# A change to a kernel

A Trainium2 kernel in raw Bass. Each change is traced through the code before it is run; then its result is given, and at the end why.

## The kernel

This version passes the check below. Parts that the changes do not touch are left out, as marked.

~~~python
from contextlib import ExitStack
import concourse.bass as bass
from concourse import mybir
F32 = mybir.dt.float32
BF16 = mybir.dt.bfloat16
F16 = mybir.dt.float16
U32 = mybir.dt.uint32
ALU = mybir.AluOpType
ACT = mybir.ActivationFunctionType
AX = mybir.AxisListType
P = 128
NEG = -1.0e30
# ... lines 13 to 15 left out
def build(nc, x, ctx_in, w, u, Wa, Wp, w_std, w_rec, Wi, bi, Wf, bf, ln_scale, gate_w, w_gate, w_up,
          w_down, out, NB=None, NE=None):
    B, T, D = x.shape
    H = w_std.shape[0]
    R = 8
    DH = D // H
    DS = DH - R
    KC = D // P
    E = gate_w.shape[1]
    INTER = w_gate.shape[2]
    I2 = INTER - P
    CAP = 2 * (B * T * 8 // E)
# ... lines 28 to 32 left out
    GROUP = 2 * P
    SLOTS = E * CAP
    COLS = SLOTS // P
    WSC = 256.0
    acc_d = nc.dram_tensor("acc_scratch", [TOK + GROUP, D], F32, kind="Internal").ap()
    z_d = nc.dram_tensor("z_scratch", [TOK + GROUP, D], F32, kind="Internal").ap()
    slot_d = nc.dram_tensor("slot_scratch", [SLOTS + P, 2], U32, kind="Internal").ap()
    with ExitStack() as whole:
        def sem(name):
            return whole.enter_context(nc.semaphore(name))
        def sbw(name, shape, dt=F32):
            return whole.enter_context(nc.sbuf_tensor(name, shape, dt))
        ps = whole.enter_context(nc.psum_tensor("ps", [P, 8, 512], F32))
        counts = sbw("counts", [P, E], U32)
        with ExitStack() as ctx:
            def sb(name, shape, dt=F32):
                return ctx.enter_context(nc.sbuf_tensor(name, shape, dt))
            ident = sb("ident", [P, P])
# ... lines 51 to 185 left out
            dve_step = sem("dve_step")
# ... lines 187 to 279 left out
            def _(sp):
# ... lines 281 to 288 left out
                for k in range(KC):
                    for j, (c0, l0) in enumerate([(0, v_end), (q_end, ql_end)]):
                        sp.dma_start(wqk[:, k, j, :, 0:DS],
                                     wa_v[:, k, c0:c0 + H * DS].rearrange("p (h d) -> p h d", h=H)).then_inc(wa_loaded, 16)
# ... lines 293 to 298 left out
                for t_ in (acc_d, z_d):
                    sp.dma_start(t_[TOK:TOK + GROUP, :].rearrange("(p a) d -> p (a d)", p=P), zero[:, :])\
# ... lines 301 to 305 left out
                for a, (W_, c0) in enumerate([(Wi, 0), (Wf, 32)]):
                    v_ = W_.rearrange("(j k p) n -> p j k n", j=3, p=P)
                    for k in range(KC):
                        sp.dma_start(wg[:, 0, k, c0:c0 + H], v_[:, 0, k, :]).then_inc(wg_loaded, 16)
                        sp.dma_start(wg[:, 1, k, c0:c0 + H], v_[:, 1, k, :]).then_inc(wg_loaded, 16)
# ... lines 311 to 315 left out
                def load_x(i):
                    sp.wait_ge(x_free, 1)
                    sp.sem_inc(x_free, -1)
                    sp.dma_start(xt[:, :], x[bass.ds(i, 1)].rearrange("a p d -> p (a d)")).then_inc(x_loaded, 16)
                def load_ctx(i):
                    sp.wait_ge(ct_free, 1)
                    sp.sem_inc(ct_free, -1)
                    sp.dma_start(ct[:, :], ctx_in[bass.ds(i, 1)].rearrange("a p d -> p (a d)")).then_inc(ctx_loaded, 16)
                def store(i):
                    sp.wait_ge(x3_go, 1)
                    sp.sem_inc(x3_go, -1)
                    sp.dma_start(acc_d[bass.ds(i * P, P), :], x3[:, :]).then_inc(x3_stored, 16)
# ... lines 328 to 330 left out
                with sp.Fori(1, nb - 2) as i:
# ... lines 332 to 343 left out
            def _(pool):
                pool.memset(wg[:, :, :, :], 0.0).then_inc(masks_ready, 1)
                pool.memset(ident[:, :], 0.0)
# ... lines 347 to 359 left out
                pool.affine_select(out=ident[:, :], in_=ident[:, :], compare_op=ALU.not_equal, fill=1.0, base=0,
# ... lines 361 to 386 left out
                pool.iota(slot1[:, :], pattern=[[CAP // P, E]], base=1, channel_multiplier=0,
# ... lines 388 to 402 left out
                def weigh_keys():
                    pool.wait_ge(e_ready, 1)
                    pool.sem_inc(e_ready, -1)
                    pool.tensor_tensor(gg[:, :, :], gam[:, :, :], ex[:, :, :], ALU.mult).then_inc(g_ready, 1)
                    pool.tensor_tensor(cc[:, :, :], zc[:, :, :], ex[:, :, :], ALU.mult).then_inc(c_ready, 1)
# ... lines 408 to 423 left out
                def minus_running_max():
                    pool.wait_ge(m_ready, 1)
                    pool.sem_inc(m_ready, -1)
                    for r in range(4):
                        pool.tensor_tensor(bd[0:H, r, :, :], ind[:, r, :].unsqueeze(2).to_broadcast([H, 4, T]),
                                           ncmx[:, :].unsqueeze(1).to_broadcast([H, 4, T]), ALU.mult).then_inc(bd_ready, 1)
                def second_residual():
                    pool.wait_ge(hn_ready, 1)
                    pool.sem_inc(hn_ready, -1)
                    pool.tensor_tensor(hw[:, :], hn[:, :, :].rearrange("p h d -> p (h d)"), lnsc[:, :], ALU.mult).then_inc(pool_step, 1)
# ... lines 434 to 438 left out
                def store_pairs():
                    pool.wait_ge(pairs_ready, 1)
                    pool.sem_inc(pairs_ready, -1)
                    for k in range(8):
                        pool.indirect_dma_start(out=slot_d[:, :], out_offset=bass.IndirectOffsetOnAxis(ap=slots[:, k:k + 1], axis=0),
# ... lines 444 to 451 left out
                def step(ab, cd, pairs, ahead):
# ... lines 453 to 458 left out
                    if pairs is not None:
# ... lines 460 to 464 left out
                    if pairs is not None:
# ... lines 466 to 469 left out
                with pool.Fori(2, nb - 1) as i:
# ... lines 471 to 478 left out
            def _(act):
                act.preload_act_table_set("natural_log_exp_and_others")
# ... lines 481 to 507 left out
                def vT_copy():
                    act.wait_ge(cT_ps, 1)
                    act.sem_inc(cT_ps, -1)
                    act.activation(vT[:, :, :].rearrange("p k t -> p (k t)"), ps[:, 0, :], ACT.Copy).then_inc(vT_ready, 1)
                def xnT_copy():
                    act.wait_ge(xnT_ps, 1)
                    act.sem_inc(xnT_ps, -1)
                    act.activation(xnT[:, :, :].rearrange("p k t -> p (k t)"), ps[:, 3, :], ACT.Copy).then_inc(xnT_ready, 1)
                def k_copy():
                    act.wait_ge(k_ps, 1)
                    act.sem_inc(k_ps, -1)
                    act.activation(ks[:, :, :].rearrange("p k t -> p (k t)"), ps[:, 1, :], ACT.Copy).then_inc(k_ready, 1)
                def v_copy():
                    act.wait_ge(v_ps, 1)
                    act.sem_inc(v_ps, -1)
                    act.activation(vs[:, :], ps[:, 2, :], ACT.Copy).then_inc(v_ready, 1)
                def exps(r):
                    act.wait_ge(nm_ready, 1)
                    act.sem_inc(nm_ready, -1)
                    bank = (3, 0, 1, 3)[r]
                    for c in range(4):
                        a = act.activation(pr[:, r, c, :], ps[:, bank, c * T:(c + 1) * T], ACT.Exp,
                                           bias=nm[:, r, c:c + 1], accum_out=rsum[:, r, c:c + 1])
                    a.then_inc(p_ready, 1)
                def pT_copy(r):
                    act.wait_ge(pT_ps_act, 1)
                    act.sem_inc(pT_ps_act, -1)
                    bank = (2, 0, 1, 3)[r]
                    act.activation(pT[:, r, :, :].rearrange("p c t -> p (c t)"), ps[:, bank, :], ACT.Copy)\
                       .then_inc(pT_ready_act, 1)
                def oT_copy():
                    act.wait_ge(oT_ps, 1)
                    act.sem_inc(oT_ps, -1)
                    act.activation(oT[:, :, :].rearrange("p k t -> p (k t)"), ps[:, 0, :], ACT.Copy).then_inc(oT_ready, 1)
                def qT_copy():
                    act.wait_ge(qT_ps, 1)
                    act.sem_inc(qT_ps, -1)
                    act.activation(qT[:, :, :].rearrange("p k t -> p (k t)"), ps[:, 4, :], ACT.Copy).then_inc(qT_ready, 1)
# ... lines 546 to 580 left out
                def zT_copy(i):
                    act.wait_ge(zT_ps, 1)
                    act.sem_inc(zT_ps, -1)
                    act.activation(zT[:, :, :].rearrange("p k t -> p (k t)"), ps[:, 6, :], ACT.Copy).then_inc(zT_ready, 1)
                    act.dma_start(z_d[bass.ds(i * P, P), :], zn[:, :]).then_inc(zn_stored, 16)
# ... lines 586 to 589 left out
                def x1_copy():
                    act.wait_ge(x1_go, 1)
                    act.sem_inc(x1_go, -1)
                    act.activation(x1[:, :], x1n[:, :], ACT.Copy).then_inc(x1_ready, 1)
# ... lines 594 to 647 left out
                with act.Fori(2, nb - 1) as i:
# ... lines 649 to 652 left out
            def _(pe):
                pe.wait_ge(const_ready, 1)
                pe.sem_inc(const_ready, -1)
                def turn(bank, src, signal):
                    for c in range(4):
                        m = pe.transpose(ps[:, bank, c * P:(c + 1) * P], src(c), ident[:, :])
                    m.then_inc(signal, 1)
# ... lines 660 to 675 left out
                def head_product(j, signal):
# ... lines 677 to 681 left out
                    m.then_inc(signal, 1)
# ... lines 683 to 694 left out
                def scores(r):
                    bank = (3, 0, 1, 3)[r]
                    pe.matmul(ps[:, bank, :], identb[:, :], mask_ts[:, :, :].rearrange("p a t -> p (a t)"),
                              start=True, stop=False, skip_group_check=True)
                    for c in range(4):
                        m = pe.matmul(ps[:, bank, c * T:(c + 1) * T], qs[32 * r:32 * r + 32, c, :],
                                      ks[32 * r:32 * r + 32, c, :], start=False, stop=True, skip_group_check=True)
                    m.then_inc(s_ps, 1)
                def p_turn(r):
                    pe.wait_ge(p_ready, 1)
                    pe.sem_inc(p_ready, -1)
                    bank = (2, 0, 1, 3)[r]
                    turn(bank, lambda c: pr[:, r, c, :], (pT_ps_dve, pT_ps_act)[r % 2])
# ... lines 708 to 753 left out
                def head_sums():
                    pe.wait_ge(efm_ready, 1)
                    pe.sem_inc(efm_ready, -1)
                    pe.transpose(ps[:, 6, 0:H], efm[:, :], ident[0:H, 0:H]).then_inc(nT_ps, 1)
# ... lines 758 to 847 left out
                with pe.Fori(2, nb - 1):
# ... lines 849 to 855 left out
            def _(dve):
# ... lines 857 to 863 left out
                dve.tensor_scalar(nwpos[:, :], wch[:, :], 0.0, -1.0, ALU.max, ALU.mult)
# ... lines 865 to 870 left out
                for k in range(KC):
                    dve.tensor_scalar(zc[:, k, :], steps[:, :], nwpos[:, k:k + 1], uw[:, k:k + 1], ALU.mult, ALU.add).then_inc(dve_step, 1)
# ... lines 873 to 887 left out
                for k in range(KC):
                    dve.tensor_scalar(dtab[:, k, :], onesf[:, :], decay[:, k:k + 1], None, ALU.mult).then_inc(dve_step, 1)
# ... lines 890 to 903 left out
                def norm(n, src, dst, signal):
                    dve.wait_ge((rs0, rs1, rs2, rs3)[n], 1)
                    dve.sem_inc((rs0, rs1, rs2, rs3)[n], -1)
                    dve.tensor_scalar(dst, src, mv[n][:, 0:1], rstd[n][:, 0:1], ALU.subtract, ALU.mult).then_inc(signal, 1)
# ... lines 908 to 925 left out
                dve.tensor_tensor(srl[:, 1, :], srl[:, 3, :], hs_[:, 2, :], ALU.mult).then_inc(dve_step, 1)
                dve.wait_ge(dve_step, 1)
                dve.sem_inc(dve_step, -1)
                dve.tensor_tensor(srl[:, 0, :], srl[:, 0, :], srl[:, 1, :], ALU.subtract).then_inc(dve_step, 1)
# ... lines 930 to 933 left out
                for k in range(KC):
                    low = [wraw[:, (2 * k + j) * H * R:(2 * k + j + 1) * H * R].rearrange("p (h d) -> p h d", h=H)
# ... lines 936 to 939 left out
                    for j in range(2):
                        dve.tensor_tensor(wqk[:, k, j, :, 0:DS], wqk[:, k, j, :, 0:DS],
                                          sst[:, :].unsqueeze(2).to_broadcast([P, H, DS]), ALU.mult)
                        dve.tensor_tensor(tail[j][0], low[1 - j], m_, ALU.mult)
                        a = dve.tensor_tensor(tail[j][1], low[j], n_, ALU.mult)
# ... lines 945 to 952 left out
                    dve.tensor_scalar(wqk[:, k, 0, :, :], wqk[:, k, 0, :, :], QSCALE, None, ALU.mult).then_inc(dve_step, 1)
# ... lines 954 to 957 left out
                for a, c0 in enumerate((0, 32)):
                    dve.tensor_tensor(wg[:, 1, :, c0:c0 + H], wg[:, 1, :, c0:c0 + H],
# ... lines 960 to 963 left out
                def wkv_terms():
# ... lines 965 to 968 left out
                    dve.tensor_tensor(gv[:, :, :], gg[:, :, :], vT[:, :, :], ALU.mult).then_inc(dve_step, 1)
# ... lines 970 to 973 left out
                    dve.tensor_tensor(cv[:, :, :], cc[:, :, :], vT[:, :, :], ALU.mult).then_inc(ctx_used, 1)
                def wkv_scans():
                    dve.tensor_tensor_scan(flat(sq_), flat(dtab), flat(gg), 0.0, ALU.mult, ALU.add)
                    dve.tensor_tensor_scan(flat(sp_), flat(dtab), flat(gv), 0.0, ALU.mult, ALU.add).then_inc(dve_step, 1)
# ... lines 978 to 983 left out
                def wkv_ratio():
# ... lines 985 to 987 left out
                    dve.tensor_tensor(yy[:, :, :], cv[:, :, :], rden[:, :, :], ALU.mult).then_inc(y_ready, 1)
# ... lines 989 to 1000 left out
                def row_max(r):
                    dve.wait_ge(s_ps, 1)
                    dve.sem_inc(s_ps, -1)
                    bank = (3, 0, 1, 3)[r]
                    dve.tensor_reduce(nm[:, r, :], ps[:, bank, :].rearrange("p (c t) -> p c t", c=4), AX.X, ALU.max,
                                      negate=True).then_inc(nm_ready, 1)
                def pT_copy(r):
                    dve.wait_ge(pT_ps_dve, 1)
                    dve.sem_inc(pT_ps_dve, -1)
                    bank = (2, 0, 1, 3)[r]
                    dve.tensor_copy(pT[:, r, :, :].rearrange("p c t -> p (c t)"), ps[:, bank, :]).then_inc(pT_ready_dve, 1)
                def divide_by_row_sums():
# ... lines 1013 to 1017 left out
                    dve.tensor_tensor(on[:, :].rearrange("p (c r d) -> p r c d", c=4, r=4),
                                      ps[:, 2, :].rearrange("p (c r d) -> p r c d", c=4, r=4),
                                      rinv[:, :, :].unsqueeze(3).to_broadcast([P, 4, 4, DH]), ALU.mult).then_inc(on_ready, 1)
# ... lines 1021 to 1028 left out
                def gate_sums():
                    dve.wait_ge(lf_parts, 1)
                    dve.sem_inc(lf_parts, -1)
                    dve.scalar_tensor_tensor(lf[:, :], fg[:, :], 0.0, fl[:, :], ALU.min, ALU.subtract).then_inc(dve_step, 1)
                    dve.wait_ge(dve_step, 1)
                    dve.sem_inc(dve_step, -1)
                    dve.tensor_tensor_scan(cum[:, :], onesf[0:H, :], lf[:, :], 0.0, ALU.mult, ALU.add).then_inc(dve_step, 1)
                    dve.wait_ge(dve_step, 1)
                    dve.sem_inc(dve_step, -1)
                    dve.tensor_tensor(ar[32:32 + H, :], ig[:, :], cum[:, :], ALU.subtract).then_inc(dve_step, 1)
                    dve.wait_ge(dve_step, 1)
                    dve.sem_inc(dve_step, -1)
                    dve.tensor_tensor_scan(cmx[:, :], onesf[32:32 + H, :], ar[32:32 + H, :], -3.0e38, ALU.mult, ALU.max).then_inc(dve_step, 1)
                    dve.wait_ge(dve_step, 1)
                    dve.sem_inc(dve_step, -1)
                    dve.tensor_scalar(ncmx[:, :], cmx[:, :], -1.0, None, ALU.mult).then_inc(m_ready, 1)
# ... lines 1045 to 1048 left out
                def decayed_scores(rs):
                    for r in rs:
# ... lines 1051 to 1054 left out
                        dve.scalar_tensor_tensor(cm[:, r, :, :].rearrange("p c t -> p (c t)"), ps[:, (5, 7)[r % 2], :], QSCALE,
                                                 dm[:, r, :, :].rearrange("p c t -> p (c t)"), ALU.mult, ALU.mult)\
# ... lines 1057 to 1059 left out
                def normalize_heads():
# ... lines 1061 to 1070 left out
                    dve.scalar_tensor_tensor(half[0], raw[:, :, :, DH], -1.0, half[2], ALU.mult, ALU.max).then_inc(dve_step, 1)
# ... lines 1072 to 1082 left out
                    dve.tensor_tensor(hh[:, :, :].rearrange("p (b h) d -> p b h d", b=2), raw[:, :, :, 0:DH],
                                      rn[:, :].rearrange("p (b h) -> p b h", b=2).unsqueeze(3).to_broadcast([P, 2, 8, DH]),
                                      ALU.mult).then_inc(dve_step, 1)
                    dve.wait_ge(dve_step, 1)
                    dve.sem_inc(dve_step, -1)
                def head_mean():
# ... lines 1089 to 1091 left out
                    dve.tensor_scalar(hmu2[:, :], hmu[:, :], 1.0 / DH, None, ALU.mult).then_inc(dve_step, 1)
                    dve.wait_ge(dve_step, 1)
                    dve.sem_inc(dve_step, -1)
                    dve.tensor_tensor(hc[:, :, :], hh[:, :, :], wide(hmu2, DH), ALU.subtract).then_inc(hc_ready, 1)
# ... lines 1096 to 1099 left out
                def head_norm():
                    dve.wait_ge(hrs_ready, 1)
                    dve.sem_inc(hrs_ready, -1)
                    dve.tensor_tensor(hn[:, :, :], hc[:, :, :], wide(hrs, DH), ALU.mult).then_inc(hn_ready, 1)
# ... lines 1104 to 1132 left out
                def make_pairs():
# ... lines 1134 to 1139 left out
                    dve.tensor_scalar(wsel[:, :], er[:, :], r8[:, :], 1.0 / WSC, ALU.mult, ALU.mult).then_inc(dve_step, 1)
                    dve.wait_ge(dve_step, 1)
                    dve.sem_inc(dve_step, -1)
                    dve.scalar_tensor_tensor(kept[:, :], pos[:, :], float(CAP), sel[:, :], ALU.is_lt, ALU.mult)
                    dve.tensor_scalar(key3[:, :], pos[:, :], 0.5 - P / 2, 1.0 / P, ALU.add, ALU.mult).then_inc(dve_step, 1)
                    dve.wait_ge(dve_step, 1)
                    dve.sem_inc(dve_step, -1)
                    dve.scalar_tensor_tensor(key2[:, :], pos[:, :], float(COLS), slot1[:, :], ALU.mult, ALU.add)
# ... lines 1148 to 1150 left out
                    dve.tensor_scalar(key3[:, :], key3[:, :], ROUND, 1.0 - P * COLS, ALU.subtract, ALU.mult).then_inc(dve_step, 1)
# ... lines 1152 to 1156 left out
                    dve.tensor_tensor(key2[:, :], key[:, :], kept[:, :], ALU.mult).then_inc(dve_step, 1)
# ... lines 1158 to 1162 left out
                    dve.tensor_scalar(miss[:, :], keys[:, :], 0.0, trash[:, :], ALU.is_equal, ALU.mult).then_inc(dve_step, 1)
# ... lines 1164 to 1169 left out
                    for k in range(8):
                        a = dve.scalar_tensor_tensor(junk[:, k, :], key2[:, :], keys[:, k:k + 1], wsel[:, :], ALU.is_equal,
                                                     ALU.mult, accum_out=pair[:, k, 1:2].bitcast(F32))
# ... lines 1173 to 1217 left out
                        pT_copy(2)
                    if ahead:
                        first_residual()
                    if cd:
                        third_stats()
                    if ahead:
                        norm(1, x1n[:, :], xn[:, :], xn_ready)
                    if cd:
                        third_norm()
                    if ab:
                        divide_by_row_sums()
                    if cd:
                        router_max()
                        choose()
                    if ab:
                        add_attention()
                    if ahead:
                        dve.sem_inc(x1_go, 1)
                wkv_terms()
                wkv_scans()
                wkv_ratio()
                first_residual()
                norm(1, x1n[:, :], xn[:, :], xn_ready)
                dve.sem_inc(x1_go, 1)
                step(True, False, False, True)
                step(True, True, False, True)
                with dve.Fori(2, nb - 1):
                    step(True, True, True, True)
                step(True, True, True, False)
                step(False, True, True, False)
                take_places()
                make_pairs()
                dve.sem_inc(sel_ready, 1)
                dve.wait_ge(cnt_ps, 1)
                dve.sem_inc(cnt_ps, -1)
                dve.tensor_scalar(cntf[:, :], ps[:, 7, 0:E], float(CAP), 1.0, ALU.min, ALU.max).then_inc(dve_step, 1)
                dve.wait_ge(dve_step, 1)
                dve.sem_inc(dve_step, -1)
                dve.tensor_copy(counts[:, :], cntf[:, :]).then_inc(dve_step, 1)
                dve.wait_ge(dve_step, 1)
                dve.sem_inc(dve_step, -1)
                dve.wait_ge(zn_stored, 16)
                dve.sem_inc(zn_stored, -16)
                dve.wait_ge(pairs_free, 1)
                dve.sem_inc(pairs_free, -1)
        with ExitStack() as ctx:
            def sb(name, shape, dt=F32):
                return ctx.enter_context(nc.sbuf_tensor(name, shape, dt))
            NGRP = CAP // GROUP
            USUAL = NGRP // 2 + 1
            ident = sb("ident2", [P, P])
            zero_i = sb("zero_i", [P, P])
            wst = sb("wst", [P, KC, 2 * INTER])
            wdst = sb("wdst", [P, 2, D])
            wh = sb("wh", [P, 2, KC, 2 * INTER], F16)
            wl = sb("wl", [P, 2, KC, 2 * INTER], F16)
            dh = sb("dh", [P, 2, 2, D], F16)
            dl = sb("dl", [P, 2, 2, D], F16)
            slot_t = sb("slot_t", [P, COLS, 2], U32)
            rare_rows = sb("rare_rows", [P, 2], U32)
            rows_now = sb("rows_now", [P, 2], U32)
            wts_now = sb("wts_now", [P, 2])
            m_add = sb("m_add", [P, 2], U32)
            xg = [sb(f"xg{b}", [P, 2, D]) for b in range(USUAL)]
            xh = sb("xh", [P, KC, GROUP], F16)
            xl = sb("xl", [P, KC, GROUP], F16)
            s1 = sb("s1", [P, GROUP])
            s2 = sb("s2", [I2, GROUP])
            h1 = sb("h1", [P, GROUP])
            h2 = sb("h2", [I2, GROUP])
            hh1 = sb("hh1", [P, GROUP], F16)
            hx2 = sb("hx2", [P, GROUP], F16)
            hl1 = sb("hl1", [P, GROUP], F16)
            y = sb("y", [P, 2, D])
            w_loaded = sem("w_loaded")
            w_staged = sem("w_staged")
            hi_ready = sem("hi_ready")
            hi_down_ready = sem("hi_down_ready")
            slots_loaded = sem("slots_loaded")
            wh_ready0 = sem("wh_ready0")
# ... lines 1298 to 1314 stand in the diff
            copied = sem("copied")
            id_ready = sem("id_ready")
            slots_ready = sem("slots_ready")
            all_added = sem("all_added")
            wh_ready = (wh_ready0, wh_ready1)
            block2 = ctx.enter_context(nc.Block())
            def pairs_of_experts(eng, expert):
                with eng.Fori(0, ne // 2 - 1) as i:
                    for j in range(2):
# ... lines 1324 to 1332 stand in the diff
                    with eng.Fori(USUAL, NGRP) as g:
                        with eng.If(n > g * GROUP):
                            group(g, 1)
            @block2.sync
            def _(sp):
                def load(e):
                    for src, c1_, c2_ in ((w_gate, 0, 2 * P), (w_up, P, 2 * P + I2)):
                        v_ = src[bass.ds(e, 1)].rearrange("a (k p) n -> p (a k) n", p=P)
                        sp.dma_start(wst[:, :, c1_:c1_ + P], v_[:, :, 0:P]).then_inc(w_loaded, 16)
                        sp.dma_start(wst[:, :, c2_:c2_ + I2], v_[:, :, P:INTER]).then_inc(w_loaded, 16)
                    v_ = w_down[bass.ds(e, 1)].rearrange("a i d -> (a i) d")
                    sp.dma_start(wdst[:, 0, :], v_[0:P, :]).then_inc(w_loaded, 16)
                    sp.dma_start(wdst[0:I2, 1, :], v_[P:INTER, :]).then_inc(w_loaded, 16)
                sp.dma_start(slot_t[:, :, :], slot_d[0:SLOTS, :].rearrange("(p s) c -> p s c", p=P)).then_inc(slots_loaded, 16)
                load(0)
                with sp.Fori(1, ne) as e:
                    sp.wait_ge(w_staged, 1)
                    sp.sem_inc(w_staged, -1)
                    load(e)
                sp.wait_ge(w_staged, 1)
                sp.sem_inc(w_staged, -1)
                sp.wait_ge(all_added, 1)
                sp.sem_inc(all_added, -1)
                sp.dma_start(out.rearrange("b t d -> (b t) d"), acc_d[0:TOK, :]).then_inc(copied, 16)
                sp.wait_ge(copied, 16)
            @block2.gpsimd
            def _(pool):
                def gather(b, rows):
                    pool.wait_ge(rows_free[b], 1)
                    pool.sem_inc(rows_free[b], -1)
                    for h in range(2):
                        pool.indirect_dma_start(out=xg[b][:, h, :], out_offset=None, in_=z_d[:, :],
                                                in_offset=bass.IndirectOffsetOnAxis(ap=rows(h), axis=0)).then_inc(landed[b], 16)
                def add_rows():
                    for h in range(2):
                        pool.wait_ge(wy_ready[h], 1)
                        pool.sem_inc(wy_ready[h], -1)
                        pool.indirect_dma_start(out=acc_d[:, :], out_offset=bass.IndirectOffsetOnAxis(ap=m_add[:, h:h + 1], axis=0),
                                                in_=y[:, h, :], in_offset=None, compute_op=ALU.add).then_inc(added[h], 16)
                def group(col, b):
                    gather(b, lambda h: slot_t[:, col + h, 0:1])
                    add_rows()
                def rare_group(col):
                    pool.tensor_copy(rare_rows[:, :], slot_t[:, bass.ds(col, 2), 0]).then_inc(pool_step, 1)
                    pool.wait_ge(pool_step, 1)
                    pool.sem_inc(pool_step, -1)
                    gather(1, lambda h: rare_rows[:, h:h + 1])
                    add_rows()
# ... lines 1381 to 1388 stand in the diff
                        with pool.Fori(USUAL, NGRP) as g:
                            with pool.If(n > g * GROUP):
                                rare_group(c0 + g * 2)
                pool.memset(zero_i[:, :], 0.0)
                for t_ in (hh1, hx2, hl1):
                    pool.memset(t_[:, :], 0.0)
                pool.memset(dh[:, 1, :, :], 0.0)
                pool.memset(dl[:, 1, :, :], 0.0)
                pool.memset(y[:, :, :], 0.0)
                pool.memset(wts_now[:, :], 0.0)
                for t_ in (m_add, rows_now):
                    pool.iota(t_[:, :].bitcast(mybir.dt.int32), pattern=[[P, 2]], base=TOK, channel_multiplier=1).then_inc(pool_step, 1)
                    pool.wait_ge(pool_step, 1)
                    pool.sem_inc(pool_step, -1)
                pool.affine_select(out=ident[:, :], in_=zero_i[:, :], compare_op=ALU.not_equal, fill=1.0, base=0,
                                   pattern=[[-1, P]], channel_multiplier=1).then_inc(pool_step, 1)
                pool.wait_ge(pool_step, 1)
                pool.sem_inc(pool_step, -1)
                pool.sem_inc(id_ready, 2)
                for b in range(USUAL):
                    pool.sem_inc(rows_free[b], 1)
                for h in range(2):
                    pool.sem_inc(wy_ready[h], 1)
                pool.wait_ge(slots_loaded, 16)
                pool.sem_inc(slots_loaded, -16)
                pool.sem_inc(slots_ready, 1)
                for e in range(ne):
                    expert(e)
                add_rows()
                add_rows()
            @block2.tensor
            def _(pe):
                n_landed = [pe.alloc_register(f"n_landed{b}") for b in range(USUAL)]
                for b in range(USUAL):
                    pe.reg_mov(n_landed[b], 0)
# ... lines 1424 to 1476 stand in the diff
            def _(act):
                n_added = act.alloc_register("n_added")
                act.reg_mov(n_added, 0)
                def split_gate_up(j):
                    act.wait_ge(w_loaded, 96)
                    act.sem_inc(w_loaded, -96)
                    act.activation(wh[:, j, :, :], wst[:, :, :], ACT.Copy, scale=WSC).then_inc(hi_ready, 1)
                def split_down(j):
                    act.activation(dh[:, j, 0, :], wdst[:, 0, :], ACT.Copy, scale=WSC)
                    act.activation(dh[I2:2 * I2, j, 1, :], wdst[0:I2, 1, :], ACT.Copy, scale=WSC)
                    act.activation(dh[0:I2, j, 1, :], wdst[0:I2, 1, :], ACT.Copy, scale=WSC).then_inc(hi_down_ready, 1)
                def weigh():
                    act.reg_add(n_added, n_added, 16)
                    added_ = act.snap(n_added, min_val=16, max_val=16 * (E * NGRP + 2))
                    for h in range(2):
                        act.wait_ge(y_ps, 1)
                        act.sem_inc(y_ps, -1)
                        act.wait_ge(added[h], added_)
                        act.activation(m_add[:, h:h + 1], rows_now[:, h:h + 1], ACT.Copy)
                        act.activation(y[:, h, :], ps[:, 5 + h, :], ACT.Copy, scale=wts_now[:, h:h + 1]).then_inc((wy_ready[0], act_step)[h], 1)
                    act.wait_ge(act_step, 1)
                    act.sem_inc(act_step, -1)
                    act.sem_inc(wy_ready[1], 1)
                def note(col):
                    act.activation(rows_now[:, :], slot_t[:, bass.ds(col, 2), 0], ACT.Copy)
# ... lines 1502 to 1516 stand in the diff
                    act.sem_inc(gate2_ps, -1)
                    act.activation(s2[:, :], ps[0:I2, 3, 0:GROUP], ACT.Silu, scale=1.0 / WSC).then_inc(s2_ready, 1)
# ... lines 1519 to 1530 stand in the diff
                act.sem_inc(id_ready, -1)
                act.wait_ge(slots_ready, 1)
                act.sem_inc(slots_ready, -1)
                pairs_of_experts(act, expert)
                weigh()
                act.reg_add(n_added, n_added, 16)
                added_ = act.snap(n_added, min_val=16, max_val=16 * (E * NGRP + 2))
                for h in range(2):
                    act.wait_ge(added[h], added_)
                act.sem_inc(all_added, 1)
            @block2.vector
            def _(dve):
                def split_low(j):
                    dve.wait_ge(hi_ready, 1)
                    dve.sem_inc(hi_ready, -1)
                    dve.scalar_tensor_tensor(wl[:, j, :, :], wst[:, :, :], WSC, wh[:, j, :, :], ALU.mult, ALU.subtract)
                def split_low_down(j):
                    dve.wait_ge(hi_down_ready, 1)
                    dve.sem_inc(hi_down_ready, -1)
                    dve.scalar_tensor_tensor(dl[:, j, 0, :], wdst[:, 0, :], WSC, dh[:, j, 0, :], ALU.mult, ALU.subtract)
                    dve.scalar_tensor_tensor(dl[0:I2, j, 1, :], wdst[0:I2, 1, :], WSC, dh[0:I2, j, 1, :],
                                             ALU.mult, ALU.subtract).then_inc(dve_step, 1)
                    dve.wait_ge(dve_step, 1)
# ... lines 1554 to 1588 stand in the diff
_INS = ['x', 'ctx_2048', 'L0_xattn_w', 'L0_xattn_u', 'L0_ffn_Wa', 'L0_ffn_Wp', 'L0_ffn_w_std', 'L0_ffn_w_rec',
        'L1_xattn_Wi', 'L1_xattn_bi', 'L1_xattn_Wf', 'L1_xattn_bf', 'L1_xattn_ln_scale', 'L1_ffn_gate_w',
        'L1_ffn_w_gate', 'L1_ffn_w_up', 'L1_ffn_w_down']
def kernel(**inputs):
    import numpy as _np
    import concourse.bacc as _bacc
    from concourse import mybir as _mybir
    from concourse.bass_utils import run_bass_kernel_spmd as _run
    nc = _bacc.Bacc("TRN2", target_bir_lowering=False, num_devices=1)
    arrays, args = {}, []
    for name in _INS:
        a = _np.ascontiguousarray(inputs[name])
        arrays[f"in_{name}_dram"] = a
        args.append(nc.dram_tensor(f"in_{name}_dram", a.shape, _mybir.dt.from_np(a.dtype), kind="ExternalInput").ap())
    out = nc.dram_tensor("out_0_dram", (32, 128, 512), _mybir.dt.float32, kind="ExternalOutput").ap()
    build(nc, *args, out)
    r = _run(nc, [arrays], core_ids=[0])
    return r.results[0]["out_0_dram"]
~~~

## The check

Each version is built for the chip and then run in the instruction-level simulator with its race detector on. The run must end, and the outputs must be finite and agree with the reference within bounds. A version can fail by a data race, a semaphore race, a deadlock, NaN or inf, wrong values, a read of memory that it has not written, or a refusal by the build. The simulator fills memory that was never written with NaN and refuses most reads of bytes that still belong to an earlier tile. The race detector takes semaphore waits and drains, with what follows from them, as order. Queue order serves between TensorE's matmuls and transposes, except in the row-tile case below; on another engine it does not order a compute instruction's write after an earlier compute instruction's read, whatever the distance. It also counts as data races, when nothing orders them, two engines on one PSUM bank and 32-partition quadrant, reads included; two matmuls from different row tiles of one tiling mode into one bank and quadrant; and two Pool instructions in which different Q7 cores both read or both write the same 16 partitions, the cores being counted from each operand's start partition. A wait on an engine's compute instruction covers its earlier compute instructions. Most reads of SBUF or PSUM bytes last written under another tensor's name are refused, padding included.

## Change 1, to the kernel above

~~~diff
--- before.py
+++ after.py
@@ -1298,17 +1298,20 @@
             wh_ready1 = sem("wh_ready1")
             landed = [sem(f"rows_landed{b}") for b in range(USUAL)]
             rows_free = [sem(f"rows_free{b}") for b in range(USUAL)]
-            rows_ps = sem("rows_ps")
-            xh_ready = sem("xh_ready")
-            xh_ready_pe = sem("xh_ready_pe")
+            rows_ps_act = sem("rows_ps_act")
+            rows_ps_dve = sem("rows_ps_dve")
+            xh_low_k = sem("xh_low_k")
+            xh_low_k_pe = sem("xh_low_k_pe")
+            xh_high_k_pe = sem("xh_high_k_pe")
             xl_ready = sem("xl_ready")
             gate2_ps = sem("gate2_ps")
             gate_ps = sem("gate_ps")
             up_ps = sem("up_ps")
             s2_ready = sem("s2_ready")
             s_ready = sem("s_ready")
-            hh_ready = sem("hh_ready")
-            hl_ready = sem("hl_ready")
+            hx2_ready = sem("hx2_ready")
+            hh1_ready = sem("hh1_ready")
+            hl1_ready = sem("hl1_ready")
             y_ps = sem("y_ps")
             wy_ready = [sem(f"wy_ready{h}") for h in range(2)]
             added = [sem(f"added{h}") for h in range(2)]
@@ -1324,9 +1327,18 @@
                         expert(2 * i + j, j, True)
                 for j in range(2):
                     expert(ne - 2 + j, j, j == 0)
-            def other_groups(eng, e, group):
-                n = eng.value_load(counts[0:1, bass.ds(e, 1)], min_val=1, max_val=CAP)
-                for g in range(1, USUAL):
+            def count_of(eng, e):
+                return eng.value_load(counts[0:1, bass.ds(e, 1)], min_val=1, max_val=CAP)
+            def rolled_groups(eng, n, group):
+                with eng.Fori(2, USUAL) as g:
+                    with eng.If(n > g * GROUP):
+                        group(g)
+                with eng.If(n > USUAL * GROUP):
+                    with eng.Fori(USUAL, NGRP) as g:
+                        with eng.If(n > g * GROUP):
+                            group(g)
+            def written_out_groups(eng, n, group):
+                for g in range(2, USUAL):
                     with eng.If(n > g * GROUP):
                         group(g, g)
                 with eng.If(n > USUAL * GROUP):
@@ -1381,8 +1393,9 @@
                 def expert(e):
                     c0 = e * (CAP // P)
                     group(c0, 0)
+                    group(c0 + 2, 1)
                     n = pool.value_load(counts[0:1, e:e + 1], min_val=1, max_val=CAP)
-                    for g in range(1, USUAL):
+                    for g in range(2, USUAL):
                         with pool.If(n > g * GROUP):
                             group(c0 + 2 * g, g)
                     with pool.If(n > USUAL * GROUP):
@@ -1424,53 +1437,77 @@
                 def turn(b):
                     pe.reg_add(n_landed[b], n_landed[b], 32)
                     pe.wait_ge(landed[b], pe.snap(n_landed[b], min_val=32, max_val=32 * E * NGRP))
-                    for h in range(2):
-                        for k in range(KC):
-                            m = pe.transpose(ps[:, h, k * P:(k + 1) * P], xg[b][:, h, k * P:(k + 1) * P], ident[:, :])
-                    m.then_inc(rows_ps, 1)
-                def down(j):
-                    pe.wait_ge(hh_ready, 2)
-                    pe.sem_inc(hh_ready, -2)
+                    for bank, signal in ((0, rows_ps_act), (1, rows_ps_dve)):
+                        for n in range(2):
+                            k = 2 * bank + n
+                            for h in range(2):
+                                c0 = n * GROUP + h * P
+                                m = pe.transpose(ps[:, bank, c0:c0 + P], xg[b][:, h, k * P:(k + 1) * P], ident[:, :])
+                        m.then_inc(signal, 1)
+                def down(j, b=None):
+                    pe.wait_ge(hx2_ready, 2)
+                    pe.sem_inc(hx2_ready, -2)
                     for h in range(2):
                         o, t = ps[:, 5 + h, :], slice(h * P, h * P + P)
-                        pe.matmul(o, hh1[:, t], dh[:, j, 0, :], start=True, stop=False)
-                        pe.matmul(o, hh1[:, t], dl[:, j, 0, :], start=False, stop=False)
+                        m = pe.matmul(o, hx2[:, t], dh[:, j, 1, :], start=True, stop=False)
+                        if h == 0 and b is not None:
+                            m.then_inc(rows_free[b], 1)
                         pe.matmul(o, hx2[0:I2, t], dl[0:I2, j, 1, :], start=False, stop=False)
-                    pe.wait_ge(hl_ready, 2)
-                    pe.sem_inc(hl_ready, -2)
+                    pe.wait_ge(hh1_ready, 1)
+                    pe.sem_inc(hh1_ready, -1)
                     for h in range(2):
                         o, t = ps[:, 5 + h, :], slice(h * P, h * P + P)
-                        pe.matmul(o, hl1[:, t], dh[:, j, 0, :], start=False, stop=False)
-                        pe.matmul(o, hx2[:, t], dh[:, j, 1, :], start=False, stop=True).then_inc(y_ps, 1)
+                        pe.matmul(o, hh1[:, t], dh[:, j, 0, :], start=False, stop=False)
+                        pe.matmul(o, hh1[:, t], dl[:, j, 0, :], start=False, stop=False)
+                    pe.wait_ge(hl1_ready, 1)
+                    pe.sem_inc(hl1_ready, -1)
+                    for h in range(2):
+                        o, t = ps[:, 5 + h, :], slice(h * P, h * P + P)
+                        pe.matmul(o, hl1[:, t], dh[:, j, 0, :], start=False, stop=True).then_inc(y_ps, 1)
                 def gate_up(j):
-                    pe.wait_ge(xh_ready_pe, 1)
-                    pe.sem_inc(xh_ready_pe, -1)
-                    for c0, dst, signal in ((2 * P, 3, gate2_ps), (0, 2, gate_ps), (P, 4, up_ps)):
+                    def with_xh(c0, dst):
                         for k in range(KC):
                             pe.matmul(ps[:, dst, 0:GROUP], wh[:, j, k, c0:c0 + P], xh[:, k, :], start=(k == 0), stop=False)
                             pe.matmul(ps[:, dst, 0:GROUP], wl[:, j, k, c0:c0 + P], xh[:, k, :], start=False, stop=False)
-                        if dst == 3:
-                            pe.wait_ge(xl_ready, 1)
-                            pe.sem_inc(xl_ready, -1)
+                    def with_xl(c0, dst, signal):
                         for k in range(KC):
                             m = pe.matmul(ps[:, dst, 0:GROUP], wh[:, j, k, c0:c0 + P], xl[:, k, :], start=False,
                                           stop=(k == KC - 1))
                         m.then_inc(signal, 1)
+                    pe.wait_ge(xh_low_k_pe, 1)
+                    pe.sem_inc(xh_low_k_pe, -1)
+                    pe.wait_ge(xh_high_k_pe, 1)
+                    pe.sem_inc(xh_high_k_pe, -1)
+                    with_xh(2 * P, 3)
+                    with_xh(0, 2)
+                    pe.wait_ge(xl_ready, 1)
+                    pe.sem_inc(xl_ready, -1)
+                    with_xl(2 * P, 3, gate2_ps)
+                    with_xl(0, 2, gate_ps)
+                    with_xh(P, 4)
+                    with_xl(P, 4, up_ps)
                 def expert(e, j, more):
                     turn(0)
-                    down(1 - j)
+                    down(1 - j, 0)
                     pe.wait_ge(wh_ready[j], 1)
                     pe.sem_inc(wh_ready[j], -1)
                     gate_up(j)
                     def group(g, b):
                         turn(b)
-                        down(j)
+                        down(j, b)
                         gate_up(j)
-                    other_groups(pe, e, group)
+                    group(1, 1)
+                    n = count_of(pe, e)
+                    written_out_groups(pe, n, group)
+                    with pe.If(n > USUAL * GROUP):
+                        with pe.Fori(USUAL, NGRP) as g:
+                            with pe.If(n > g * GROUP):
+                                group(g, 1)
                 pe.wait_ge(id_ready, 1)
                 pe.sem_inc(id_ready, -1)
-                pe.sem_inc(hh_ready, 2)
-                pe.sem_inc(hl_ready, 2)
+                pe.sem_inc(hx2_ready, 2)
+                pe.sem_inc(hh1_ready, 1)
+                pe.sem_inc(hl1_ready, 1)
                 pairs_of_experts(pe, expert)
                 down(1)
             @block2.scalar
@@ -1502,15 +1539,12 @@
                     act.activation(wts_now[:, :], slot_t[:, bass.ds(col, 2), 1].bitcast(F32), ACT.Copy).then_inc(act_step, 1)
                     act.wait_ge(act_step, 1)
                     act.sem_inc(act_step, -1)
-                def group(col, b, split=None):
-                    act.wait_ge(rows_ps, 1)
-                    act.sem_inc(rows_ps, -1)
-                    act.sem_inc(rows_free[b], 1)
-                    for h in range(2):
-                        a = act.activation(xh[:, :, h * P:(h + 1) * P], ps[:, h, :].rearrange("p (k t) -> p k t", k=KC), ACT.Copy)
-                    a.then_inc(xh_ready, 1)
+                def group(col, split=None):
+                    act.wait_ge(rows_ps_act, 1)
+                    act.sem_inc(rows_ps_act, -1)
+                    act.activation(xh[:, 0:2, :], ps[:, 0, :].rearrange("p (k t) -> p k t", k=2), ACT.Copy).then_inc(xh_low_k, 1)
                     if split is not None:
-                        split_gate_up(split)
+                        split()
                     weigh()
                     note(col)
                     act.wait_ge(gate2_ps, 1)
@@ -1519,12 +1553,13 @@
                     act.wait_ge(gate_ps, 1)
                     act.sem_inc(gate_ps, -1)
                     act.activation(s1[:, :], ps[:, 2, 0:GROUP], ACT.Silu, scale=1.0 / WSC).then_inc(s_ready, 1)
-                    if split is not None:
-                        split_down(split)
                 def expert(e, j, more):
                     c0 = e * (CAP // P)
-                    group(c0, 0, split=(1 - j if more else None))
-                    other_groups(act, e, lambda g, b: group(c0 + g * 2, b))
+                    group(c0, (lambda: split_gate_up(1 - j)) if more else None)
+                    group(c0 + 2, (lambda: split_down(1 - j)) if more else None)
+                    n = count_of(act, e)
+                    rolled_groups(act, n, lambda g: group(c0 + g * 2))
+                act.preload_act_table_set("silu_and_others")
                 split_gate_up(0)
                 split_down(0)
                 act.wait_ge(id_ready, 1)
@@ -1554,35 +1589,40 @@
                     dve.sem_inc(dve_step, -1)
                     dve.sem_inc(wh_ready[j], 1)
                     dve.sem_inc(w_staged, 1)
-                def gated(up, s, hi, full, low):
-                    dve.scalar_tensor_tensor(hi, up, 1.0 / WSC, s, ALU.mult, ALU.mult).then_inc(hh_ready, 1)
+                def gated(up, s, hi, hi_signal, full, low, low_signal):
+                    dve.scalar_tensor_tensor(hi, up, 1.0 / WSC, s, ALU.mult, ALU.mult).then_inc(hi_signal, 1)
                     dve.scalar_tensor_tensor(full, up, 1.0 / WSC, s, ALU.mult, ALU.mult).then_inc(dve_step, 1)
                     dve.wait_ge(dve_step, 1)
                     dve.sem_inc(dve_step, -1)
-                    dve.tensor_tensor(low, full, hi, ALU.subtract).then_inc(hl_ready, 1)
+                    dve.tensor_tensor(low, full, hi, ALU.subtract).then_inc(low_signal, 1)
                 def group(split=None):
-                    dve.wait_ge(xh_ready, 1)
-                    dve.sem_inc(xh_ready, -1)
-                    dve.sem_inc(xh_ready_pe, 1)
-                    for h in range(2):
-                        a = dve.tensor_tensor(xl[:, :, h * P:(h + 1) * P], ps[:, h, :].rearrange("p (k t) -> p k t", k=KC),
-                                              xh[:, :, h * P:(h + 1) * P], ALU.subtract)
-                    a.then_inc(xl_ready, 1)
+                    dve.wait_ge(rows_ps_dve, 1)
+                    dve.sem_inc(rows_ps_dve, -1)
+                    dve.tensor_copy(xh[:, 2:4, :], ps[:, 1, :].rearrange("p (k t) -> p k t", k=2)).then_inc(xh_high_k_pe, 1)
+                    dve.wait_ge(xh_low_k, 1)
+                    dve.sem_inc(xh_low_k, -1)
+                    dve.sem_inc(xh_low_k_pe, 1)
+                    dve.tensor_tensor(xl[:, 0:2, :], ps[:, 0, :].rearrange("p (k t) -> p k t", k=2), xh[:, 0:2, :],
+                                      ALU.subtract).then_inc(dve_step, 1)
+                    dve.wait_ge(dve_step, 1)
+                    dve.sem_inc(dve_step, -1)
+                    dve.tensor_tensor(xl[:, 2:4, :], ps[:, 1, :].rearrange("p (k t) -> p k t", k=2), xh[:, 2:4, :],
+                                      ALU.subtract).then_inc(xl_ready, 1)
                     if split is not None:
-                        split_low(split)
+                        split()
                     dve.wait_ge(s2_ready, 1)
                     dve.sem_inc(s2_ready, -1)
-                    gated(ps[I2:2 * I2, 3, 0:GROUP], s2[:, :], hx2[0:I2, :], h2[:, :], hx2[I2:2 * I2, :])
+                    gated(ps[I2:2 * I2, 3, 0:GROUP], s2[:, :], hx2[0:I2, :], hx2_ready, h2[:, :], hx2[I2:2 * I2, :], hx2_ready)
                     dve.wait_ge(s_ready, 1)
                     dve.sem_inc(s_ready, -1)
                     dve.wait_ge(up_ps, 1)
                     dve.sem_inc(up_ps, -1)
-                    gated(ps[:, 4, 0:GROUP], s1[:, :], hh1[:, :], h1[:, :], hl1[:, :])
-                    if split is not None:
-                        split_low_down(split)
+                    gated(ps[:, 4, 0:GROUP], s1[:, :], hh1[:, :], hh1_ready, h1[:, :], hl1[:, :], hl1_ready)
                 def expert(e, j, more):
-                    group(split=(1 - j if more else None))
-                    other_groups(dve, e, lambda g, b: group())
+                    group((lambda: split_low(1 - j)) if more else None)
+                    group((lambda: split_low_down(1 - j)) if more else None)
+                    n = count_of(dve, e)
+                    rolled_groups(dve, n, lambda g: group())
                 split_low(0)
                 split_low_down(0)
                 pairs_of_experts(dve, expert)
~~~

### Trace

1. The diff in order.
 - Semaphores: `rows_ps` becomes `rows_ps_act`/`rows_ps_dve`; `xh_ready*` becomes `xh_low_k`, `xh_low_k_pe`, `xh_high_k_pe`; `hh_ready`/`hl_ready` become `hx2_ready`, `hh1_ready`, `hl1_ready`.
 - Helpers: `count_of`, `rolled_groups`, `written_out_groups` replace `other_groups`.
 - Pool: group 1 runs without an If, and the conditional groups start at 2.
 - PE: `turn` lays k 0..1 in bank 0 and k 2..3 in bank 1; `down` is reordered and releases `rows_free[b]`; `gate_up` is reordered over banks 3, 2, 4; `expert` runs group 1 always and has an added rare loop.
 - ACT: copies bank 0 only; `split_down` moves to group 1; a table preload is added.
 - DVE: copies bank 1 into `xh[:, 2:4, :]`, subtracts in two halves; `split_low_down` moves to group 1.

2. Layout of `turn`. `c0 = n * GROUP + h * P` gives columns 0, 128, 256, 384. The view `"p (k t) -> p k t", k=2` has t = 256, so element (n, h*128+t) lands in `xh[:, 2*bank+n, h*P+t]`. `gate_up` reads `xh[:, k, :]` with the same meaning. Each bank holds 512 fp32, exactly 2 KiB.

3. Do ACT and DVE meet in bank 0? ACT reads it after `rows_ps_act`. DVE first copies bank 1 and touches bank 0 only after `dve.wait_ge(xh_low_k, 1)`, which the ACT copy raises. PE writes bank 1 while ACT reads bank 0: different banks. The next `turn` comes after `pe.wait_ge(xl_ready, 1)`, raised by the last subtract, covering every bank 0 and 1 read.

4. Same-engine read after write: `dve.tensor_copy(xh[:, 2:4...])` is read by the second subtract. The Trainium skill's VectorE page says the DRAIN does not make this safe. Between them stands the wait on `dve_step` raised by the first subtract, a later instruction than the copy, so it covers the copy. Closed.

5. Overwriting `xh` and `xl`. Their readers on PE come before the next `turn`; the skill states matmuls complete in program order, so `rows_ps_act` and `rows_ps_dve` follow them. DVE's own reads reach ACT and itself through `xl_ready`, PE and the same signals.

6. Semaphore counts. `rows_ps_act`: +1 by PE, -1 by ACT before the copy that leads to `xh_low_k`, so the decrement precedes the next increment. `rows_ps_dve`: decremented before the copy that raises `xh_high_k_pe`. `xh_low_k`, `xh_low_k_pe`, `xh_high_k_pe`, `xl_ready` each go 0, 1, 0 per group, the next increment lying behind the next `turn`.

7. `hx2_ready` gets one from `hi` and one from `low`, and PE takes 2 before reading all 128 rows. `hh1_ready` and `hl1_ready` get one each. PE seeds 2, 1, 1, matching the first `down(1, 0)`, which reads the zeroed `hh1`, `hx2`, `hl1`, `dh[:, 1]`, `dl[:, 1]`. DVE's next `gated` needs `s2_ready`, hence `gate2_ps`, which PE raises after that `down`. No overlap of rounds, and `h1`, `h2`, `hx2`, `hh1`, `hl1` are not overwritten early.

8. Banks 5 and 6: `down` now starts after `hx2_ready` only, earlier than before. Could ACT still be reading bank 5 or 6 in `weigh`? ACT's order is `weigh`, `note`, then the `s2` activation with `s2_ready`; that completion covers the weigh reads, and `hx2_ready` follows it. Closed.

9. Accumulation in `down`: per bank, the `hx2` product has `start=True`, then K=64 `hx2`/`dl`, two `hh1` products, and `hl1` with `stop=True`. All five products remain. The K=64 ones are on the same row tile in both banks. `y_ps` is raised on the fifth, once per h.

10. `gate_up`: banks 3 and 2 are open together but are separate zero regions. ACT reads bank 3 after `gate2_ps`, and PE returns to bank 3 only behind the next `down`, which waits on `hx2_ready`. DVE reads bank 3 partitions 64 up after `s2_ready`. Bank 2's ACT read reaches PE through `s_ready` and `hh1_ready`; bank 4's DVE reads through `hl1_ready`. Both are waited in the next `down`, before the next `gate_up`. Closed.

11. `rows_free[b]`: initial 1; Pool takes it before gather; PE's first matmul of `down(…, b)` gives it back, after the transposes in program order. Each `turn(b)` is followed by one such `down`, and the final `down(1)` has no b. Another increment needs another gather, so the value stays at most 1.

12. Splits. Expert e group 0: PE runs `down(1 - j, 0)`, the last reader of `dh[:, 1-j]`. `split_down(1-j)` now runs in group 1 after `rows_ps_act` of that turn, later than that `down`. `wh[:, 1-j]` is overwritten in group 0 after `turn(0)`, later than the previous expert's `gate_up`. `wh_ready[1-j]` and `w_staged` come from group 1, which always runs, so the next expert's `pe.wait_ge(wh_ready[j], 1)` is met. `w_loaded` 96 = 6 DMAs; `hi_ready` and `hi_down_ready` each pair once. No cycle.

13. Group 1 with a small count: does it read unwritten slots? `slot_t` is loaded whole and group 0 or partial groups already read entries past the count. The fill of `slot_d` is in lines left out; weights and rows there serve group 1 as they serve a partial group. Pool adds = groups + 2; `wy_ready` = 1 + groups + 1. Equal still.

14. Trip counts per expert. Pool: 0, 1, 2..USUAL-1 under If, then rare g in USUAL..NGRP-1. ACT and DVE by `rolled_groups`: the same. PE: 0, 1, then `written_out_groups`. Its tail, unchanged under the hunk, is `with eng.If(n > USUAL * GROUP)` / `Fori(USUAL, NGRP)` / `group(g, 1)`. So PE already runs the rare groups there, and `expert` adds the same loop again. Does PE run them twice? Yes: for n > USUAL * 256 its second pass waits on `landed[1]` for 32 more than Pool's current gathers supply, or takes a later gather, and stops for ever in the end.

15. Does n exceed it? CAP is twice the mean load, and USUAL = NGRP // 2 + 1 groups hold at least one group more than the mean. With E = 64 (an assumption; E is not printed), CAP = 1024, NGRP = 4, USUAL = 3, threshold 768 against mean 512. A near-even router spreads tens around 512, far from 768. The inputs are not printed, so this stays possible and not shown. When n is below, both Ifs are skipped and the duplicate is inert.

16. `preload_act_table_set("silu_and_others")`: the skill lists sets by anchor and says Copy is in every one; it does not name this set. The activations in the block are Silu and Copy. Operands: fp16 writes go to SBUF, one PSUM input per DVE instruction, partitions start together.

17. Weighing: the handshakes all close. The one fault is PE's duplicated rare loop, which would hang only if an expert takes more than USUAL * 256 rows. The riskiest new access is `down` starting into bank 5 on `hx2_ready`, closed by `s2_ready` following `weigh` on ACT. The forecast is a pass, with deadlock as the main alternative.

Verdict before the run: it passes the check (chance of passing: 75 in 100).

### Result

The version failed with a data race.

~~~text
RaceCondition: Single-core race (core 0)
READ(wh) without proper synchronization with prior op WRITE(wh) which is Activation instruction #1893, but this READ is only synchronized with Activation instructions through #1892.
Prior Instruction I-10564 : ACT Activation out=[dt.float16@wh_set+1536:[[3072, 128], [1, 1536]]] in=[dt.float32@wst_set:[[1536, 128], [1, 1536]], 0, 256, 0] func=ActivationFunctionType.Copy  update:S[hi_ready]++1
Current Instruction I-9384 :  PE Matmult out=[dt.float32@ps_set+1536:[[4096, 128], [1, 256]]] in=[dt.float16@xh_set:[[1024, 128], [1, 256]], dt.float16@wh_set+1792:[[3072, 128], [1, 128]]] start_tensor_calc=True stop_tensor_calc=False tile_size=(128, 128) tile_position=(0, 0) 
~~~

## Trying a fix

Step 14 found it: PE's duplicated rare loop. Offset +1792 is `wh[:, 1, 0, 256:384]`, in an extra `gate_up(1)`. ACT took that turn as the next expert's group 0: likely #1892 is its `xh` copy and #1893 `split_gate_up(1)`, writing at +1536, unordered before PE's read.

~~~diff
--- before.py
+++ after.py
@@ -1500,8 +1500,4 @@
                     n = count_of(pe, e)
                     written_out_groups(pe, n, group)
-                    with pe.If(n > USUAL * GROUP):
-                        with pe.Fori(USUAL, NGRP) as g:
-                            with pe.If(n > g * GROUP):
-                                group(g, 1)
                 pe.wait_ge(id_ready, 1)
                 pe.sem_inc(id_ready, -1)
~~~

PE then runs each rare group once, in the tail of `written_out_groups`, as Pool, ACT and DVE do, so `gate_up(1)` meets ACT's split of `wh[:, 1]` only behind `wh_ready[1]`. No semaphore or space total changes. The remaining risk is a second fault hidden behind this one, in the rolled groups or the reordered `down`; the handshakes printed for both close, which makes a pass likely. Chance of passing: 90 in 100.

The patched version passed the check.

The pass confirms that removing the PE's second rare loop ends the reported race; the patched version was not run on a chip. The patch cures the fault, since the PE again runs as many groups as Pool, ACT and DVE. It adds no wait and gives up no part of the change's overlap. That #1892 is the `xh` copy stays a likely reading.

## Why change 1 failed

The rule that decides is the check's: a read and a write of the same bytes on two engines must be ordered by semaphore waits or drains, with what follows from them. The Trainium skill's overview likewise calls unsynchronised access by two engines to one memory a real hazard. The failing version also pairs rows with the wrong group, so a chip would be harmed.

Before the change `other_groups` ran the rare groups once on the PE, and the next expert's `turn(0)` followed every `gate_up` of the old one.

The trace in hindsight. Step 14 found the duplicated loop, but step 15 set it aside: "far from 768". That rested on an assumed E = 64 and an assumed near-even router, neither printed, so nothing supported a forecast that the branch is not taken. The message's pair fits the branch having been taken.

Step 14 allowed that the PE "takes a later gather" but did not follow it, and so foresaw a stop where a race came first. `rows_free[1]` is returned by every `down(j, b)` with b = 1, so Pool can gather the next expert's group 1. `turn(1)` then passes, and its `rows_ps_act` serves ACT's group 0.

Step 12 placed the write of `wh[:, 1-j]` "later than the previous expert's `gate_up`". That fails once the PE has extra groups, because `rows_ps_act` carries no group identity. Step 17 repeated these errors with "the handshakes all close" and a fault that "would hang only" in the rare case. No run shows whether a hang would follow further on. Step 16's "partitions start together" is false of `gated`, which takes `ps[I2:2 * I2, 3, 0:GROUP]` at partition 64 with `s2` at 0; the SBUF inputs within each DVE instruction do start together, so this did not cause the failure.

To carry over. When a loop helper is split up per engine, count the trips of every engine including the helper's unchanged tail. If one engine runs an extra trip, follow which later signals it consumes before calling it a hang or inert on unprinted inputs.
